# A change to a kernel

A Trainium2 kernel in Tile. Each change is traced through the code before it is run; then its result is given, and at the end why.

## The inputs

From the reference program:

~~~python
kernel_name = 'mk_gnn_preln_d1_gnn_r8_1a4c0d'
_drawn_inputs = setup_inputs
def setup_inputs(seed: int=0):
    np.random.seed(seed)
    _w = jnp.asarray
    def _rec_inputs():
        import jax
        import jax.numpy as jnp
        _gk = jax.random.key(seed)
        x = -0.0005121 + 1.001 * jax.random.normal(jax.random.fold_in(_gk, 1), (6250, 64), jnp.float32)
        _s = jax.random.randint(jax.random.fold_in(_gk, 2), (100000,), 0, 6250, jnp.int32)
        _d = jax.random.randint(jax.random.fold_in(_gk, 3), (100000,), 0, 6250, jnp.int32)
        _loop = jnp.arange(6250, dtype=jnp.int32)
        src = jnp.concatenate([_s, _d, _loop])
        dst = jnp.concatenate([_d, _s, _loop])
        _o = jnp.argsort(dst, stable=True)
        src = src[_o]
        dst = dst[_o]
        edge_attr_64 = -8.16379e-05 + 0.999858 * jax.random.normal(jax.random.fold_in(_gk, 12), (206250, 64), jnp.float32)
        return (x, src, dst, edge_attr_64)
    x, src, dst, edge_attr_64 = _rec_inputs()
    def _L0_gnn_setup():
        import jax, jax.numpy as jnp
        import numpy as np
        N_NODES = 6250
        N_EDGES = 200000
        HID = 64
        key = jax.random.key(seed)
        ks = jax.random.split(key, 8)
        node_feat = jax.random.normal(ks[0], (N_NODES, HID), dtype=jnp.float32)
        edge_feat = jax.random.normal(ks[1], (N_EDGES, HID), dtype=jnp.float32)
        src = jax.random.randint(ks[2], (N_EDGES,), 0, N_NODES, dtype=jnp.int32)
        dst = jax.random.randint(ks[3], (N_EDGES,), 0, N_NODES, dtype=jnp.int32)
        s1 = 1.0 / np.sqrt(HID)
        s2 = 1.0 / np.sqrt(2 * HID)
        W1 = jax.random.uniform(ks[4], (HID, 2 * HID), jnp.float32, -s1, s1)
        b1 = jax.random.uniform(ks[5], (2 * HID,), jnp.float32, -s1, s1)
        W2 = jax.random.uniform(ks[6], (2 * HID, HID), jnp.float32, -s2, s2)
        b2 = jax.random.uniform(ks[7], (HID,), jnp.float32, -s2, s2)
        return {'node_feat': node_feat, 'edge_feat': edge_feat, 'src': src, 'dst': dst, 'W1': W1, 'b1': b1, 'W2': W2, 'b2': b2}
    _L0_gnn_all = _L0_gnn_setup()
    _L0_gnn_in = {k: v for k, v in _L0_gnn_all.items() if k in ('W1', 'b1', 'W2', 'b2')}
    del _L0_gnn_all
    return {'x': x, 'src': src, 'dst': dst, 'edge_attr_64': edge_attr_64, 'L0_gnn_W1': _L0_gnn_in['W1'], 'L0_gnn_b1': _L0_gnn_in['b1'], 'L0_gnn_W2': _L0_gnn_in['W2'], 'L0_gnn_b2': _L0_gnn_in['b2']}
def setup_inputs(seed=0):
    import zlib
    import numpy as np
    out = dict(_drawn_inputs(seed))
    spreads = {}
    factors = {'L0_gnn_b1': 7.07, 'L0_gnn_b2': 3.761}
    for name, (base, spread) in spreads.items():
        noise = np.random.default_rng([zlib.crc32(name.encode()), seed]).standard_normal(out[name].shape)
        drawn = base * np.exp(spread * noise) if base else spread * noise
        out[name] = jnp.asarray(drawn.astype(out[name].dtype))
    for name, factor in factors.items():
        out[name] = (out[name] * factor).astype(out[name].dtype)
    return out
~~~

## The kernel

This version passes the check below. Parts that the changes do not touch are left out, as marked.

~~~python
import struct
from contextlib import ExitStack
import concourse.bass as bass
import concourse.tile as tile
from concourse import mybir
from concourse.bass import ds
from concourse.masks import make_identity
from concourse._compat import with_exitstack
F32 = mybir.dt.float32
BF16 = mybir.dt.bfloat16
I32 = mybir.dt.int32
I16 = mybir.dt.int16
U8 = mybir.dt.uint8
F8 = mybir.dt.float8e5
F32R = mybir.dt.float32r
AF = mybir.ActivationFunctionType
OP = mybir.AluOpType
AX = mybir.AxisListType
PSUM = bass.MemoryType.PSUM
P = 128
N = 6250
E = 206250
D = 64
HID = 128
EPS = 1e-5
NP = 126
J = 8
G = -(-E // (P * J))
GN = 256
GB = 2
W = 42
CN = 42
JQ = 4
JP = 3
CT = JQ * JP
CE = CT * P
CQ = JP * P
QS = (0, 9, 20, 24)
WQ = 18
QP = 32
assert WQ <= QP and JQ * QP == 128 and QS[-1] + WQ == CN
WR = 64
WR_BITS = 6
ACOLS = N + W + WR
GP = 20
GA = G - GP
EA = GA * P * J
JL = 4
assert (E - (G - 1) * P * J) <= P * JL and J % JL == 0
HI = 49
LO_BITS = 7
DST_BITS = 13
V = 3
SLOTS = 127
NX = 14
BT = 84
BN = V * BT
NW = 23
SB = 3
ST = 6
STEPS = BT // ST
FRESH = 8
SC = ST * V
TURNS = (13, 8, 3)
TURN = ((0, "k"), (1, "0"), (2, "1"), (2, "v"), (3, "p"))
SPLITS = (10, 15, 17)
CLEARS = (61, 47, 33, 19, 18)
# ... lines 68 to 83 stand in the diff
WPC = 64
TILES = (NW - 1) * BT + BTL
NWIN = TILES - NX
NS = NWIN * V
IC = -(-NWIN // P)
PC = -(-IC // 2)
FAR = 16383
NC = NS // CN
CV = CN // V
assert NC * CN == NS and BN % CN == 0 and CV * V == CN and NX == CV
RC = P // JQ
NT = -(-NC // RC)
L1 = 256
NR = GN * P * J // L1 // P
Q1 = 64
QA = Q1 + P
assert Q1 % 32 == 0 and Q1 + 96 <= GA < QA
DUMP = N + 2
A8 = 8
WS = 4
WL = 2
WE = 4
MARK = 0x4300
DIGIT_BITS = 0x4200
ONE = 0x3c
TOP = 0x60
HOTS = 3
ROWS = 3
EB = 36
HT = 18
R = 7 * EB
assert EB % HT == 0 and HT % ST == 0 and 32 * WS == P and 32 * WL >= HI and STEPS % 2 == 0 and FRESH % 2 == 0
HEAD_US = 1.7
STEP_US = 1.04
GATHER_US = 2.0
WORDS_US = 1.7
LAND_US = 4.0
NEED_P = N - 31 * GP - 6
OPENING_US = 8.0
def four_bytes(byte):
    return struct.unpack("<f", bytes([byte] * 4))[0]
@with_exitstack
def gnn_kernel(ctx: ExitStack, tc: tile.TileContext, x, src_t, dst_t, dst_g, edge, w1, b1, w2, b2, out):
    nc = tc.nc
    start = [b * BN - (NX * V if b > SB else 0) for b in range(NW)] + [NS]
    while start[-1] < N:
        start.append(min(start[-1] + BN, N))
    NB = len(start) - 1
    pairs = [(start[b + 1] - start[b]) // 2 for b in range(NB)]
    assert max(pairs) == NP and 2 * sum(pairs) == N
    def nodes(b):
        return start[b + 1] - start[b]
    def columns_of_block(b):
        return BN if b < NW - 1 else BTL * V
    def block_of(n):
        b = min(n // STEPS, NW - 1)
        return b, n - b * STEPS
    consts = ctx.enter_context(tc.tile_pool(name="consts", bufs=1))
    dram = ctx.enter_context(tc.tile_pool(name="dram", bufs=1, space=bass.MemoryType.DRAM))
    ps = ctx.enter_context(tc.tile_pool(name="ps", bufs=2, space=PSUM))
    work = ctx.enter_context(tc.tile_pool(name="work", bufs=2))
    small = ctx.enter_context(tc.tile_pool(name="small", bufs=1))
    table = dram.tile([HI * P, D], F32, name="table")
    packed = dram.tile([QA * P * J, 1], I32, name="packed")
    packed_1 = dram.tile([(Q1 + 1) * P * J, 1], I32, name="packed_1")
    agg = consts.tile([P, ACOLS], F32, name="sums")
    h2 = consts.tile([P, HI, 2 * D], F32R, name="h2")
    kq = consts.tile([P, 2, R, 2, 2], BF16, name="kq")
    kv = consts.tile([P, R, 2, 2], BF16, name="kv")
    hotb = consts.tile([P, HOTS, HT, (WS + WL) * A8], I32, name="hotb")
    late = ctx.enter_context(tc.tile_pool(name="late", bufs=1))
    pools = [tc.tile_pool(name=n, bufs=1, reuse_waits="tile") for n in ("lists", "other")]
    pr = pools[0].__enter__()
    order = tc.manual_schedule()
    order.__enter__()
    firsts_i = small.tile([P, NR], I32, name="firsts_i")
    nc.sync.dma_start(firsts_i.unsqueeze(2), dst_g.rearrange("q h (r k) -> q (h r) k", k=L1)[:, :, 0:1])
    src = pr.tile([P, GA * J], I32, name="src")
    dstn = pr.tile([P, 2, P * J], I32, name="dstn")
    dst_rows = dst_g.rearrange("q h k -> (q h) k")
# ... lines 164 to 179 left out
    starts = small.tile([1, NT * RC], F32, name="starts")
# ... lines 181 to 213 left out
    for k, of in enumerate((1.0 - W, 0.5, WQ - 0.5)):
        nc.gpsimd.memset(edge_w[:, k:k + 1], of)
    needed = small.tile([1, GP], F32, name="needed")
    nc.gpsimd.iota(needed, pattern=[[31, GP]], base=NEED_P, channel_multiplier=0,
                   allow_small_or_imprecise_dtypes=True)
# ... lines 219 to 275 left out
    pf = ps.tile([P, IC], F32, tag="po", name="pf", bufs=1)
# ... lines 277 to 302 left out
        at = rows_at + i * L1 if i < 11 else squares_at + (i - 11) * L1
# ... lines 304 to 314 left out
    rel = consts.tile([P, NT * RC, JQ, JP], BF16, name="rel")
# ... lines 316 to 320 left out
    cols = small.tile([P, NT + 1], F32, name="cols")
    cols_i = small.tile([P, NT], I32, name="cols_i")
# ... lines 323 to 330 left out
    def chunk_rows(c0, c1):
        px = known.pop(("s", c0))
# ... lines 333 to 342 left out
    def chunk_columns(t0, t1, tag="po", bufs=1):
        px = ps.tile([P, NT + 1], F32, tag=tag, name="pcols", bufs=bufs)
        quarters = known.pop(("q", t0))
        rows = [(t, quarters[:, (t - t0) * RC:(t - t0 + 1) * RC, :]) for t in range(t0, t1)]
        if t0 == 0:
            rows.append((NT, row_n))
        for t, of in rows:
            nc.tensor.matmul(px[:, t:t + 1], of.rearrange("o c q -> o (c q)"), ones[0:1, 0:1], start=True, stop=True)
        known["t", t0] = px
    def chunk_index(t0, t1):
        px = known.pop(("t", t0))
        nc.vector.tensor_copy(cols_i[:, t0:t1], px[:, t0:t1])
        nc.vector.tensor_scalar(cols[:, t0:t1], px[:, t0:t1], -float(CN), float(CN * EA), op0=OP.mult, op1=OP.add)
        if t0 == 0:
            nc.vector.tensor_copy(cols[:, NT:], px[:, NT:])
# ... lines 358 to 362 left out
    def chunk_nodes(t):
        dst = dsts.pop(t)
        relq = dst.bitcast(F32)
        nc.vector.tensor_scalar(relq, dst, cols[:, NT:], float(CN * RC * t), op0=OP.subtract, op1=OP.subtract)
        nc.vector.scalar_tensor_tensor(relq, iota_q, cols[:, t:t + 1], relq, op0=OP.subtract, op1=OP.max)
        known["n", t] = relq
    def chunk_turn(t):
        relq = known.pop(("n", t)).rearrange("r (p k) -> r k p", k=JP)
        pt = ps.tile([P, JP, P], F32, tag="po", name="pdst", bufs=1)
# ... lines 372 to 378 left out
    for b in range(NW):
# ... lines 380 to 383 left out
    of_block = [[u for u, unit in enumerate(units) if unit[0] == b] for b in range(NW)]
# ... lines 385 to 395 left out
            feats[u][k] = work.tile([P, CT, D], F32, name="feat", bufs=FEATS)
# ... lines 397 to 410 left out
    def chunk_sum(u, c):
        _, _, n, i = units[u]
        at = (i * GB + c) * D
        for k in range(JP):
            for q in range(JQ):
                j = q * JP + k
                nc.tensor.matmul(bank[q * QP:q * QP + WQ, at:at + D], hot_of[u][:, c, j, :], feats[u][c][:, j, :],
                                 start=(k == 0), stop=(k == JP - 1))
        for k in range(c, c + 1 if c < n - 1 else GB):
            load_chunk(u + FEATS // GB, k)
    def take_sums(b):
        n = sum(units[u][2] for u in of_block[b]) * D
# ... lines 423 to 434 left out
    def chunk_place(u):
# ... lines 436 to 446 left out
    def add_sums():
        for g, pa in to_add:
            done_at[g] = max(made)
            to = agg[:, ds(bases.pop(g), W)]
# ... lines 451 to 458 left out
    def sum_group(g, tiles):
        b = g % GB
        pa = bank[:, 512 - GB * W:].rearrange("p (b w) -> p b w", b=GB)[:, b, :]
        hot = hot_g.pop(g)
# ... lines 463 to 468 left out
        to_add.append((g, sum_p))
# ... lines 470 to 489 left out
    def norm_var(k):
        h0, h1 = thirds[k]
        nc.vector.tensor_reduce(var[:, h0:h1], squares.pop(k), AX.X, OP.add)
# ... lines 493 to 508 left out
        at = squares_at + 4 * L1 + h0 * D
# ... lines 510 to 513 left out
    def split_lower(k):
        h0, h1 = thirds[k]
        nc.vector.tensor_tensor(h2[:, h0:h1, D:], xh[:, h0:h1], uppers.pop(k), op=OP.subtract)
# ... lines 517 to 560 left out
        part, of = slice(e * P * JL // J, (e + 1) * P * JL // J), slice((G - 1) * J + e * JL, (G - 1) * J + (e + 1) * JL)
# ... lines 562 to 579 left out
    def unpack(i0, n, p, base, checked):
        words = words_of.pop(i0)[:p, :n]
# ... lines 582 to 620 left out
    def turn_values(i, p):
        code = unpacked.pop(i)
        pw = ps.tile([P, 512], F32, tag="po", name="pw", bufs=1)[:, :2 * P].rearrange("s (i k) -> s i k", k=2)
# ... lines 624 to 632 left out
    def key_copies(i, q, cols):
        pk = turned["k", i] if q == 0 else turned.pop(("k", i))
        for a, n, at in in_ring(cols):
# ... lines 636 to 639 left out
    def value_powers(i, cols):
        pw = turned.pop(("v", i))
        for a, n, at in in_ring(cols):
# ... lines 643 to 667 left out
        pn = ps.tile([P, IC], F32, tag="po", name="pnext", bufs=1)
# ... lines 669 to 671 left out
    def second_flags():
        ends, pn = flags["ends"], flags.pop("next")
# ... lines 674 to 678 left out
        prk = ps.tile([P, IC], F32, tag="po", name="prk", bufs=1)
# ... lines 680 to 684 left out
    def second_picks():
        flag, ends, prk = flags["flag"], flags["ends"], flags.pop("rank")
        fl = small.tile([P, 4, IC], F32, name="fl")
        rank, one = fl[:, 0, :], fl[:, 1, :]
        of = fl[:, 2:4, :].rearrange("p a i -> p i a")
# ... lines 690 to 698 left out
        pick, of, one = flags["pick"], flags["of"], flags["one"]
        pxn = ps.tile([P, 2 + NX], F32, tag="po", name="pxn", bufs=1)
# ... lines 701 to 706 left out
    def second_found():
        px, pn = flags.pop("found")
# ... lines 709 to 713 left out
    def second_fetch():
        queue.insert(0, (WORDS_US / 2, lambda: fetch_words(2 * PC, 1, NX, [flags.pop("i")[:, :]])))
# ... lines 716 to 720 left out
        over = ps.tile([P, 512], F32, tag="po", name="over", bufs=1)[:, :GP * J]
# ... lines 722 to 727 left out
        over = ps.tile([P, 512], F32, tag="po", name="over", bufs=1)[:, :m]
# ... lines 729 to 736 left out
        pb = ps.tile([P, 3], F32, tag="po", name="pb", bufs=1)
# ... lines 738 to 740 left out
    def limits_found():
        pb = known.pop("b")
# ... lines 743 to 754 left out
        at = work.tile([P, EB, 2, A8], BF16, name="at", bufs=1)
        of = work.tile([P, EB, 2, WE], BF16, name="of", bufs=1)
# ... lines 757 to 769 left out
        at, of = codes[j * HT // EB]
# ... lines 771 to 778 left out
    def count(n):
# ... lines 780 to 787 left out
        of = pc.bitcast(U8).rearrange("p (m h k) -> p h m k", h=WPC, k=4)
        for u, v, c in ring_runs(b, s * SC, s * SC + m * V):
            to = ring[:, :, c:c + v - u].rearrange("p h (m k) -> p h m k", k=V)
            u, v = u // V - s * ST, v // V - s * ST
            ends = (0, FIRST, own) if b < NW - 1 and s == STEPS - 2 else (0, own)
            for h, z in zip(ends, ends[1:]):
# ... lines 794 to 802 left out
    after = consts.tile([P, HI * D], F32, tag="x", name="after")
    XB = 4
    spare = {}
    at = [0]
# ... lines 807 to 810 left out
    kept = [(b, min(b + XB, NW), b // XB % 2) for b in range(0, NW, XB)] + [(NW, NB, 2)]
    xs = [cut(n * 2 * D)[:NP].rearrange("p (b k d) -> p b k d", b=n, k=2) for n in (XB, XB, NB - NW)]
# ... lines 813 to 817 left out
    hids.append(spare["by_node"][:, :BN])
    hots_p = [cut(J * W) for _ in range(GB)]
    hids.append(hots_p[0][:, :BN])
    spare["hotp"] = [a.rearrange("p (j w) -> p j w", j=J) for a in hots_p]
    SECONDS = [(SB + 1) * STEPS + FRESH + 1 + 4 * k for k in range(-(-NX // 2))]
    def add_products(b):
        pv = pvs.pop(b)
# ... lines 825 to 843 left out
        b0, b1, slot = kept[g]
        assert all(b in stored for k in range(g) if kept[k][2] == slot for b in range(*kept[k][:2]))
# ... lines 846 to 856 left out
        b0, b1, slot = kept[g]
# ... lines 858 to 864 left out
    def mlp_hidden(b, k=0):
        n = start[b + 1] - start[b]
        made[b >= NW] = start[b + 1]
# ... lines 868 to 873 left out
        po = ps.tile([P, 2, D], F32, tag="pc" if k else "po", name="po", bufs=2 if k else 1)
# ... lines 875 to 877 left out
    def mlp_add(b):
        assert b in biased
        y = xs_of[b][:pairs[b]]
        nc.vector.tensor_tensor(y, outs.pop(b)[:pairs[b]], y, op=OP.add)
# ... lines 882 to 894 left out
    def fetch_h(g):
        if g not in parts_of:
            load_h(g)
        for j in range(tiles_of(g)):
            queue.append((GATHER_US, lambda j=j: gather(
                parts_of[g][:, j, :], table[:, :], src_p[:, (g - GA) * J + j:(g - GA) * J + j + 1], OP.add)))
        queue.append((0.0, lambda: fetched.setdefault(g, pool[0])))
    fetched = {}
    def pool_until(us):
        while queue and pool[0] <= us:
            cost, f = queue.pop(0)
            pool[0] += cost
            f()
    def features_h(g):
        read_bases(g, 1)
        sum_group(g, parts_of.pop(g))
        if g + ROWS < G:
            fetch_h(g + ROWS)
    fetch_pair(0)
    for i in range(4, 11):
        fetch_row(i)
    seek(2, 2)
    norm_var(0)
    for i in range(11, IC):
        fetch_row(i)
    src_turn(1)
    norm_var(1)
    firstp = small.tile([1, GP], F32, name="firstp")
    nc.vector.tensor_copy(firstp, firstp_i[:, GA % 2:])
    pe = ps.tile([P, GP], F32, tag="po", name="pe", bufs=1)
    nc.tensor.matmul(pe, ones[0:1, :], firstp, start=True, stop=True)
    seek(4, 2)
    set_by_scalar(fixed[:, :, :WS * A8], four_bytes(ONE))
    seek(6, 1)
    nc.scalar.activation(row2, pe, AF.Copy)
    src_copy(1)
    for f in unpack_pair(0):
        f()
    turn(0, P, columns(0))
    place(2, 5)
    chunk_starts(0, 2 * RC, "pc", 2)
    norm_mean(2)
    norm_center(2)
    src_merge(1)
    everything = packed.rearrange("(q k) o -> q (k o)", k=P * J)
    nc.sync.dma_start(everything[Q1:], dstn[:, 1])
    nc.sync.dma_start(everything[:Q1], dstn[:Q1, 0])
    for g in range(GA, GA + 2):
        load_h(g)
    encode(0)
    rows_of_tiles(0)
    pools[0].__exit__(None, None, None)
    ring = ctx.enter_context(pools[1]).tile([P, HI, (STEPS + FRESH) * SC], F32R, name="ring")
    norm_var(2)
    seek(7, 4)
    norm_root()
    chunk_rows(0, 2 * RC)
    chunk_quarters(0, 2)
    chunk_columns(0, 2, "pc", 2)
    chunk_index(0, 2)
    fetch_dst(0)
    fetch_dst(1)
    fetch_pair(2)
    seek(11, 2)
    norm_scale()
    for k in range(3):
        norm_h(k)
    src_hi = late.tile([P, GP * J], I32, tag="part", name="src_hi")
    table_rows(src_p, src_hi)
    load(0)
    for g in range(GA + 2, GA + ROWS):
        load_h(g)
    load(1)
    load(2)
    before = {
        2: [lambda: [fetch_h(g) for g in range(GA, GA + ROWS)], lambda: seek(13, 2)],
        5: [lambda: chunk_nodes(0)],
        6: [lambda: chunk_turn(0)],
        8: [lambda: place(7, 8)],
        18: [find_groups],
# ... lines 975 to 982 stand in the diff
    }
    for k, n in enumerate(CLEARS):
        before.setdefault(n, []).append(lambda k=k: clear(k, len(CLEARS)))
    for n in range(2 * RP):
        before.setdefault(106 + 14 * n, []).append(lambda n=n: inside_rel(n))
    for k in range(3):
        before.setdefault(SPLITS[k], []).append(lambda k=k: split_upper(k))
        before.setdefault(SPLITS[k] + 1, []).append(lambda k=k: split_lower(k))
    for n, f in zip(SECOND, (second_ends, second_flags, second_ranks, second_picks, second_words, second_found, second_fetch)):
        before.setdefault(n, []).append(f)
    def deadline(c):
        return c // EB * EB // ST - EB // ST + AHEAD - 1
    turns = {}
    tops = {}
    def encoded(n):
        return ((n - AHEAD) * ST // EB + 2) * EB
    def unpack_later(n, f):
        fs = []
        before.setdefault(n, []).append(lambda: fs.extend(f()))
        for k in range(4):
            before.setdefault(n + k, []).append(lambda k=k: fs[k]())
    def turn_later(n, i, p, cols):
        for k, f in TURN:
            (turns if f in "kv" else tops).setdefault(n + k, []).append(
                {"k": lambda: turn_keys(i, p), "v": lambda: turn_values(i, p), "0": lambda: key_copies(i, 0, cols),
                 "1": lambda: key_copies(i, 1, cols), "p": lambda: value_powers(i, cols)}[f])
    for i in range(1, IC):
        c0, c1 = columns(i)[0][2], columns(i)[-1][2] + columns(i)[-1][1] - columns(i)[-1][0]
        n = min((n for n in range(deadline(c0) + 1 - TURN[-1][0]) if n % STEPS in (TURNS if i > 2 else (4 * i - 2,)) and c1 - R <= encoded(n)),
                key=lambda n: (i > 2 and TURNS.index(n % STEPS), -n))
        if i > 1 and i % 2 == 0:
            ahead = 9 if i > 2 else 4
            before.setdefault(max(n - 16 - ahead, 3), []).append(lambda i=i: i > 2 and queue.insert(
                0, (WORDS_US * 2, lambda: fetch_pair(i))))
            unpack_later(n - ahead, lambda i=i: unpack_pair(i))
        assert n <= (NW - 1) * STEPS + 7
        turn_later(n, i, P, columns(i))
    n = 27
    assert n + TURN[-1][0] <= deadline(SX)
    unpack_later(n - 4, lambda: unpack(2 * PC, 1, NX, second_b, NX))
    turn_later(n, 2 * PC, NX, [(0, NX, SX)])
    for t in range(1, NT):
        n = 78 + 14 * t
        before.setdefault(n, []).append(lambda t=t: t > 1 and queue.insert(0, (GATHER_US, lambda: fetch_dst(t))))
        n = 49 if t == 1 else 87 + 14 * t
        before.setdefault(n, []).append(lambda t=t: chunk_nodes(t))
        before.setdefault(n + 3, []).append(lambda t=t: chunk_turn(t))
    def clock(n):
        return n * HEAD_US if n < STEPS else STEPS * HEAD_US + (n - STEPS) * STEP_US
    for g in range(len(kept)):
        n = 40 + 4 * g if g < 2 else 94 if kept[g][2] == 2 else XB * g * STEPS + 10
        before.setdefault(n, []).append(lambda g=g: residual(g))
        before.setdefault(min(n + 12, NSTEP - 1), []).append(lambda g=g: add_b2(g))
# ... lines 1036 to 1041 stand in the diff
        for k, f in zip((0, late, late + 1, late + 2), (mlp_hidden, mlp_product, mlp_add, mlp_store)):
# ... lines 1043 to 1056 stand in the diff
        def f():
            add_sums()
            for m in range(NW + 1, NB):
                if (start[m + 1] + 30) * (E / N) <= upto * P * J and m not in queued:
                    queued.add(m)
                    ready.append(m)
        at_step(n, f)
    assert len(PART) == FRESH + 1
    for n in range(NSTEP):
        b, s = block_of(n)
        for f in tops.get(n, []) + before.get(n, []):
            f()
        if n % 2:
            count(n)
        if n % (HT // ST) == 0:
# ... lines 1072 to 1077 stand in the diff
            add_products(b - 1)
            if b - 1 > SB:
                ready.append(b - 1)
        if n in SECONDS:
            k = SECONDS.index(n)
            add_seconds(2 * k)
            if 2 * k + 2 >= NX:
                ready[:0] = range(SB + 1)
        if s in LAYERS and ready:
            mlp(ready.pop(0), n, LAYERS[s])
        for f in later.pop(n, []) + turns.pop(n, []):
            f()
        if n >= 3:
            if s in (GROUPS if b < NW - 1 else LAST_GROUPS) and h_next < G and fetched.get(h_next, 1e9) + LAND_US <= clock(n + 2):
                group_hot(h_next)
                at_step(n + 2, features_h, h_next)
                h_next += 1
                add_later(n + 5)
            if n == 3:
                pool[0] = clock(n - 1) + OPENING_US
            pool_until(clock(n) + LAND_US)
    pool_until(2 * NSTEP * STEP_US)
    for n in sorted(later):
        for f in later[n]:
            f()
    add_sums()
    b = NW - 1
    take_sums(b)
    ends = [m for m in range(NW + 1, NB) if m not in queued and
            (start[m + 1] + 30) * (E / N) <= h_next * P * J] + ready
    queued.update(ends)
    ends = sorted(ends + [m for m in range(NW, NB) if m not in queued])
    queued.update(ends)
    rest = range(h_next, G)
    for g in rest[:GB]:
        group_hot(g)
    def last_group(g):
        add_sums()
        if g >= h_next + GB:
            group_hot(g)
        features_h(g)
    early = len([m for m in ends if m < NW])
    assert all(m < NW for m in ends[:early])
    placed = [(lambda: [chunk_place(u) for u in of_block[b]], 0)]
    pieces = []
    for m in ends[:early]:
        pieces += [(lambda m=m: mlp_hidden(m, 0), 4)] + placed + [
            (lambda m=m: mlp_product(m, 0), 2), (lambda m=m: [mlp_add(m), mlp_store(m)], 0)]
        placed = []
    pieces += placed + [(lambda g=g: last_group(g), 3) for g in rest] + [(add_sums, 3)]
    for k, m in enumerate(ends[early:], 1):
        pieces += [(lambda k=k, m=m: mlp_hidden(m, k % 3), 8), (lambda k=k, m=m: mlp_product(m, k % 3), 0),
                   (lambda m=m: [mlp_add(m), mlp_store(m)], 0)]
    whole, done, past = max(HI, sum(n for _, n in pieces)), 0, 0
    for f, n in pieces:
        f()
        past += n
        products(b, done, HI * past // whole)
        done = HI * past // whole
    products(b, done, HI)
    add_products(b)
    k = (len(ends) - early + 1) % 3
    mlp_hidden(b, k)
    mlp_product(b, k)
    mlp_add(b)
    mlp_store(b)
    for g in range(GA, G):
        assert done_at[g] <= 31 * (g - GA) + NEED_P, (g, done_at[g], 31 * (g - GA) + NEED_P)
    order.__exit__(None, None, None)
    odd = nc.values_load(odd_i, min_val=0, max_val=4)
    with tc.If(odd > 0):
        nc.vector.memset(agg, 0.0)
        firsts_of = hotb[:, 0].rearrange("p i w -> p (i w)")[:, :G].bitcast(F32)
        bases_of = hotb[0:1, 1].rearrange("p i w -> p (i w)")[:, :G]
        top = small.tile([P, 2, 2], F32, name="top")
        dst4 = [work.tile([P, P * J // 2], I32, tag="feat", bufs=FEATS, name="dst4") for _ in range(4)]
        for k in range(4):
            nc.sync.dma_start(dst4[k], dst_g[:, k // 2, k % 2 * (P * J // 2):(k % 2 + 1) * (P * J // 2)])
        wides = [work.tile([1, G], dt, tag="hotf", name="wides") for dt in (F32, I32)]
        for which in (OP.min, OP.max):
# ... lines 1158 to 1163 left out
            pe2 = ps.tile([P, GN], F32, tag="po", name="pe2", bufs=1)
# ... lines 1165 to 1195 left out
                pr2 = ps.tile([D, WR], F32, tag="po", name="pr2", bufs=1)
# ... lines 1197 to 1208 left out
def kernel(x, src, dst, edge_attr_64, L0_gnn_W1, L0_gnn_b1, L0_gnn_W2, L0_gnn_b2):
# ... lines 1210 to 1233 left out
    args = [nc.dram_tensor(f"in_{k}", a.shape, mybir.dt.from_np(a.dtype), kind="ExternalInput").ap()
            for k, a in arrays.items()]
    args.append(nc.dram_tensor("out_y", (N, D), F32, kind="ExternalOutput").ap())
# ... lines 1237 to 1240 left out
~~~

## The check

Each version is built for the chip and then run in the instruction-level simulator with its race detector on. The run must end, and the outputs must be finite and agree with the reference within bounds. A version can fail by a data race, a semaphore race, a deadlock, NaN or inf, wrong values, a read of memory that it has not written, or a refusal by the build. The simulator fills memory that was never written with NaN and refuses most reads of bytes that still belong to an earlier tile. Tile gives a tile its slot at its first write; tiles of one tag take their slots in the order in which the code first writes them, while other ready work may be reordered; a deadlock over slots is found when the kernel is built.

## Change 1, to the kernel above

~~~diff
--- before.py
+++ after.py
@@ -68,16 +68,17 @@
 SECOND = (9, 10, 11, 12, 13, 14, 15)
 FIRST = 12
 PART = (0, 0, 12, 12, 24, 24, 36, 36, HI)
-CHUNKS = ((9, 9), (11, 11), (13, 13))
+EARLY_CHUNKS = ((9, 9), (11, 11), (13, 13))
+CHUNKS = ((7, 9), (9, 11), (13, 15))
 FEATS = 6
 FIRST_CHUNKS = ((9, 9), (11, 11), (13, 13))
 LAST_CHUNKS = ((5, 5), (9, 9))
-HOT_AT = (3, 6, 10)
-TAKE = (4, 0)
-PLACE = (6, 3)
-GROUPS = (1, 3)
+HOT_AT = (3, 5, 10)
+TAKE = (4, 0, 2)
+PLACE = (6, 3, 5)
+GROUPS = (1, 7)
 LAST_GROUPS = (1, 5)
-LAYERS = {11: 2, 5: 2}
+LAYERS = {11: 2, 7: 2}
 BY_VECTOR = 24
 BTL = 56
 PAIR = 2 * ST
@@ -975,8 +976,8 @@
         87: [lambda: chunk_starts(2 * RC, NC)],
         89: [lambda: chunk_rows(2 * RC, NC)],
         90: [lambda: chunk_quarters(2, NT)],
-        93: [lambda: chunk_columns(2, NT)],
-        95: [lambda: chunk_index(2, NT)],
+        92: [lambda: chunk_columns(2, NT)],
+        93: [lambda: chunk_index(2, NT)],
         100: [lambda: outside(0), lambda: outside(1)],
         (NW - 1) * STEPS + 2: [limits],
         (NW - 1) * STEPS + 4: [limits_found],
@@ -1036,6 +1037,7 @@
     ready = []
     queued = set()
     later = {}
+    soon = {}
     def at_step(step, f, *a):
         later.setdefault(step, []).append(lambda: f(*a))
     def mlp(m, n, late):
@@ -1043,14 +1045,18 @@
             at_step(n + k, f, m)
     for b in range(NW):
         n = b * STEPS
-        for u, at_c, at_h in zip(of_block[b], FIRST_CHUNKS if b == 0 else CHUNKS if b < NW - 1 else LAST_CHUNKS, HOT_AT):
+        for u, at_c, at_h in zip(of_block[b], FIRST_CHUNKS if b == 0 else EARLY_CHUNKS if b == 1 else CHUNKS if b < NW - 1 else LAST_CHUNKS, HOT_AT):
             at_step(n + (at_c[0] - 2 if b == 0 else at_h), chunk_hot, u)
             for c in range(units[u][2]):
-                at_step(n + at_c[c], chunk_sum, u, c)
+                k = at_c[c]
+                when = later
+                if 1 < b < NW - 1:
+                    when = soon if k in (7, STEPS + 1) else turns if (k, c) == (9, 0) else later
+                when.setdefault(n + k, []).append(lambda u=u, c=c: chunk_sum(u, c))
         if b < NW - 1:
-            at_step(n + STEPS + TAKE[b > 0], take_sums, b)
+            at_step(n + STEPS + TAKE[min(b, 2)], take_sums, b)
             for u in of_block[b]:
-                at_step(n + STEPS + PLACE[b > 0], chunk_place, u)
+                at_step(n + STEPS + PLACE[min(b, 2)], chunk_place, u)
     h_next = GA
     def add_later(n):
         upto = h_next
@@ -1072,6 +1078,8 @@
             rows_of_tiles(n // (HT // ST) + 1)
         if n % (EB // ST) == AHEAD and n // (EB // ST) * EB + EB < TILES:
             encode(n // (EB // ST) + 1)
+        for f in soon.pop(n, []):
+            f()
         if b and 1 <= s < FRESH:
             products(b - 1, PART[s], PART[s + 1])
         if b and s == FRESH:
~~~

### Trace

1. The hunks, in order.
- Constants: `EARLY_CHUNKS` takes the old `CHUNKS`; `CHUNKS` becomes ((7, 9), (9, 11), (13, 15)); `HOT_AT[1]` 6 to 5; `TAKE` and `PLACE` gain third entries 2 and 5; `GROUPS` (1, 3) to (1, 7); `LAYERS` key 5 to 7. These move uses of `bank`, tags "feat", "po" and "hotf", and `hids`.
- `before`: `chunk_columns(2, NT)` 93 to 92, `chunk_index(2, NT)` 95 to 93; PSUM tile "pcols", tag "po", one slot.
- New dict `soon`.
- Scheduling loop: `chunk_sum` for blocks 2 to NW-2 goes to `soon`, `turns` or `later`; `take_sums` and `chunk_place` are indexed by `min(b, 2)`.
- Main loop: `soon.pop(n, [])` runs before `products`.

2. Sizes. STEPS = 84 // 6 = 14, NW = 23, NC = 5670 // 42 = 135 (TILES = 22·84 + 56 = 1904, NWIN = 1890, NS = 5670), NT = 5. A full block has BN / CN = 6 chunks, three units of GB = 2. Order inside a step: `tops`, `before`, `count`, `soon`, `products`, `add_products`, `mlp`, `later`, `turns`, group logic. A lambda closure fault? `lambda u=u, c=c` binds both, and `k` is not captured.

3. New schedule, block b = 2, n = 28.
- Unit 0: `chunk_hot` at 31; c0 at 35 (`soon`), c1 at 37 (`later`).
- Unit 1: `chunk_hot` at 33; c0 at 37 (`turns`, after unit 0's c1), c1 at 39.
- Unit 2: `chunk_hot` at 38; c0 at 41, c1 at 43 (`soon`, k = 15).
- `take_sums(2)` at 28 + 14 + 2 = 44; `chunk_place` at 47.

Is the last chunk summed before it is taken? 43 precedes 44. `turns.setdefault` extends the same dict that `turn_later` fills, and `turns.pop(n, [])` runs each step. For b = 21: n = 294, last chunk at 309, take at 310, place at 313, all below 308 + 56 // 6 = 317.

4. Overwrite of `bank` by the next block. `chunk_sum` writes `bank[q * QP:q * QP + WQ, at:at + D]`, `at = (i * GB + c) * D`, columns 0 to 383. Block 3's first sum is at 49, after `take_sums(2)` at 44. Block 1: last sum 27, take at 28 (`TAKE[1] = 0`), block 2 starts at 35. Block 22: first sum at 308 + 5 = 313, after the take at 310. Block 21's place falls in that same step and is queued earlier in `later[313]`; it follows `take_sums`, so the columns are already out. Each quadrant q opens with `start=(k == 0)` and closes within one call, so no two groups in one quadrant are open together. `sum_group` uses columns 512 - 84 = 428 upward and is one call too. Readers and writers of one bank are serialised by Tile.

5. One-hot tiles. Old order per block: hot0 (3), hot1 (6), sums0 (9), hot2 (10), sums1 (11), sums2 (13), next hot0 (17). At most two are live. New order: hot2 of block b-1 ends at s = 1, hot0 at 3, hot1 at 5, hot0 ends at 9, hot2 at 10, hot1 ends at 11, hot2 ends at 15. Still two. The tag of these tiles and the body of `group_hot` are left out. `group_hot` moves from s = 3, with `features_h` at 5, to s = 7, with `features_h` at 9. In the old schedule the group tile of s = 3 lived over steps 3 to 5 beside hot0 only, and the one of s = 1 ended at step 3 after hot0 was written, since `chunk_hot` was queued first in `later`. In the new one it lives over 7 to 9 beside hot0 and hot1. `hots_p = [cut(J * W) for _ in range(GB)]` and `spare["hotp"]` are dedicated spans for groups, which points to separate storage.

6. `hids.append(hots_p[0][:, :BN])` aliases a hidden buffer onto group storage. The main loop calls `mlp_hidden` through `at_step(n + k, f, m)`, so `k=0` there; k = 1, 2 appear only in the tail. The alias is not touched by moving `LAYERS`.

7. Tag "po", one slot: does any span overlap? `mlp` at s = 7: hidden at 7, `mlp_product` at 9 writes `po`, `mlp_add` at 10 reads it. At s = 11: product 13, add at next s = 0. Turns: `turn_values` at n + 2 writes `pw`, `value_powers` at n + 3 in `tops`. With n % 14 = 13: write s = 1, read at the top of s = 2. With 8: write at s = 10 in `turns`, after `mlp_add` in `later` at 10; read at the top of 11. With 3: write 5, read at the top of 6. So `po` from s = 9 is read in `later[10]` before `pw` is written in `turns[10]`; the order closes it. The old key 5 held s = 7 to 8, which is now free.

8. `chunk_turn` allocates "po" in `before`. For t = 1 it runs at 52 (s = 10), for t > 1 at 90 + 14t, 118 for t = 2, s = 6, after `tops`. Step 52 falls inside the span s = 9 to 10 if an `mlp` starts at step 49. Is `ready` filled by then? `ready.append(b - 1)` needs `b - 1 > SB`, first at b = 5; `ready[:0] = range(SB + 1)` comes at the last of SECONDS, 65 + 24 = 89. `add_later` queues m ≥ 24, with `start[m + 1]` above 5670: (5670 + 252 + 30)·33 = 196416 needs `upto` ≥ 192; GA = 202 - 20 = 182, so ten groups, at two per block no earlier than block 4 or 5. Step 49 is in block 3, so `ready` is empty there.

9. The moved `chunk_columns`. Step 89 is s = 5, 91 is s = 7, 92 is s = 8, 93 is s = 9. `mlp` at 91 writes `po` at 93 in `later`; "pcols" is written at 92 and read at 93 in `before`, ahead of it. This is why the pair moved. A `pw` written at 92 would need n = 90, s = 6, not in TURNS. `chunk_starts` at 87, `chunk_rows` at 89 and `chunk_quarters` at 90 are unmoved. `outside` at 100 (s = 2), `inside_rel` at s = 8 and `limits` at 310 to 312 (s = 2 to 4): their readers are left out, but `mlp_add` at s = 0 and products at s = 9 lie outside those steps. In block 22 an `mlp` at 315 leaves its add in `later[318]`, drained by `for n in sorted(later)`; s = 11 is not reached there.

10. Feature loads. `load_chunk(u + FEATS // GB, k)` follows each sum of (u, c), into six slots. Sum order is u0c0, u0c1, u1c0, u1c1, u2c0, u2c1, as before; the `turns` choice keeps (9, c0) behind (9, c1). Each new tile takes a slot already read. Loads need `starts_i`, which `chunk_rows` writes for the later chunks at 89, unmoved. `chunk_hot` needs `rel`: tile t covers chunks from 32t, so t = 1 starts at chunk 32, block 5, far after step 52; t = 2 at chunk 64, block 10, step 140 or later, after 118.

11. Late sums against readers of `agg`. `chunk_place(b)` is at s = 5 of block b + 1, before `add_products` at s = 8 and any `mlp_hidden(b)` at s = 11. For blocks 0 to 3, `mlp` starts after 89. `add_later(n + 5)` for the group at s = 7 runs at 12, after `features_h` at 9; for s = 1 at 6. The `pa` halves alternate by `g % GB`, with an `add_sums` between reuses. The final assert `done_at[g] <= 31 * (g - GA) + NEED_P` depends on `made[True]`; the queue condition uses `upto`, the groups already added, and `done_at` takes `max(made)`, where block 21 ends at 5502 and NEED_P = 5624. Throughput of `mlp` stays two per block, of groups two per block.

12. Forecast. The riskiest new access is `mlp_product`'s write to the single "po" slot at s = 9, closed by `later.pop(n, []) + turns.pop(n, [])` and by `chunk_index` at 93 in `before`. A slot deadlock in left-out tags or the `done_at` assert remains possible, but no printed line produces either. The version is expected to pass.

Verdict before the run: it passes the check (chance of passing: 77 in 100).

### Result

The version passed the check. It also gave the right result on a Trainium2 chip.

## Why change 1 passed

A near version deadlocked:

~~~text
DeadlockException: Deadlock detected!
Tile po_2826 (needed by I-2827, InstMatmult from kernel.py::877) is waiting for a slot of tag 'po' (without tag= or offset=, a tile's tag is its name) of pool 'ps' (bufs=1); all of that tag's slots are held by pcols_2792.
Tile feat_2846 (needed by I-2847, InstDMACopy from kernel.py::398) is waiting for a slot of tag 'feat' (without tag= or offset=, a tile's tag is its name) of pool 'work' (bufs=6); all of that tag's slots are held by feat_2467, feat_2514, feat_2554, feat_2591, feat_2764, feat_2824.
If the tiles on a line above must be live at the same time, raise bufs= for their tag or give some of them another tag.
[cut]
~~~

From that version to this one:

~~~diff
--- before.py
+++ after.py
@@ -977,6 +977,6 @@
         89: [lambda: chunk_rows(2 * RC, NC)],
         90: [lambda: chunk_quarters(2, NT)],
-        93: [lambda: chunk_columns(2, NT)],
-        95: [lambda: chunk_index(2, NT)],
+        92: [lambda: chunk_columns(2, NT)],
+        93: [lambda: chunk_index(2, NT)],
         100: [lambda: outside(0), lambda: outside(1)],
         (NW - 1) * STEPS + 2: [limits],
~~~

The weakest place is tag "po" with `bufs=1`. The rule comes from the message: a new tile of the tag waits until the holder frees the slot.

Moving the `LAYERS` key from 5 to 7 starts an `mlp` at step 91 (s = 7), since `ready` was filled at step 89. `mlp_product` then writes `po` at 93 and `mlp_add` reads it at 94.

The near version kept `93: chunk_columns(2, NT)` and `95: chunk_index(2, NT)`. "pcols" took the slot in `before` at 93, ahead of the product in `later`, which matches "all of that tag's slots are held by pcols_2792". The cycle likely closes on VectorE under `tc.manual_schedule()`. `mlp_add` at 94 needs `po` and is written before the copies of `chunk_index` at 95, which free "pcols". The wait of `feat_2846` is likely a consequence. The build found the deadlock, so no program reached a chip.

This version writes "pcols" at 92 and reads it at 93 in `before`, which runs ahead of `later.pop(n, [])`, so the slot is free for the product. In the original kernel key 5 protected steps 93 and 95: the `mlp` of step 89 held "po" over 91 to 92, and the next product came at 97. This version also gave the right result on a chip.

The trace in hindsight. Step 9 decided it: "pcols" lives over steps 92 to 93 and is freed before the `po` write at 93.

Step 8 is false in "(5670 + 252 + 30)·33 = 196416 needs `upto` ≥ 192" and "ten groups". For m = 24, `start[25]` is 6174, so (6174 + 30)·33 = 204732 needs `upto` ≥ 200, eighteen groups past GA = 182. The conclusion that `ready` is empty at step 49 stands. Step 11's "`chunk_place(b)` is at s = 5 of block b + 1" holds only for b ≥ 2: `PLACE[min(b, 2)]` gives s = 6 for block 0 and s = 3 for block 1, both unchanged and both before s = 8.

Left-out lines carried steps 5 and 6 (one-hot tags, `group_hot`, the index into `hids`), the end step 317 behind steps 3 and 9, the readers of `outside` and `inside_rel`, and step 10's claim that the loads need `starts_i`. The pass settles step 12's two doubts: no slot deadlock occurred and the `done_at` assert held.

To carry over. When a change moves the step at which a `bufs=1` tag is first written, list every tile of that tag with its write step and last read step, one-off entries such as those in `before` included, and check that no two spans overlap, using the order of calls inside a step.
